# A change to a kernel

A Trainium2 kernel in raw Bass. Each change is traced through the code before it is run; then its result is given, and at the end why.

## The inputs

The reference program's inputs, by name, type and shape:

~~~text
x: float32 [4, 256, 128]
ctx_1024: float32 [4, 512, 128]
L0_attn_position_embeddings: float32 [25, 128]
L0_attn_Wq: float32 [128, 128]
L0_attn_Wk: float32 [128, 128]
L0_attn_Wv: float32 [128, 128]
L0_attn_Wpost: float32 [128, 128]
L0_attn_Wrel: float32 [128, 128]
L0_attn_per_dim_scale: float32 [16]
L0_xattn_cos: float32 [512, 32]
L0_xattn_sin: float32 [512, 32]
L0_xattn_ln_lat_g: float32 [128]
L0_xattn_ln_lat_b: float32 [128]
L0_xattn_ln_ctx_g: float32 [128]
L0_xattn_ln_ctx_b: float32 [128]
L0_xattn_Wq: float32 [128, 1024]
L0_xattn_Wkv: float32 [128, 2048]
L0_xattn_Wo: float32 [1024, 128]
L0_xattn_bo: float32 [128]
L0_ffn_P_w: float32 [64, 128]
L0_ffn_U1: float32 [12, 64]
L0_ffn_U2: float32 [12, 64]
L0_ffn_U3: float32 [12, 64]
L0_ffn_W1: float32 [12, 512, 128]
L0_ffn_W2: float32 [12, 128, 512]
L0_ffn_b2: float32 [12, 128]
~~~

## The kernel

This version passes the check below. Parts that the changes do not touch are left out, as marked.

~~~python
from contextlib import ExitStack
import numpy as np
import concourse.bass as bass
from concourse import mybir
P = 128
BANK = 512
F32 = mybir.dt.float32
F32R = mybir.dt.float32r
ALU = mybir.AluOpType
ACT = mybir.ActivationFunctionType
AX_X = mybir.AxisListType.X
def decoder_layer(nc, x, ctx_in, pos, a_wq, a_wk, a_wv, a_wpost, a_wrel, a_pds,
                  rope_cos, rope_sin, lat_g, lat_b, ctx_g, ctx_b, x_wq, x_wkv, x_wo, x_bo,
                  f_pw, f_u1, f_u2, f_u3, f_w1, f_w2, f_b2, out):
    B, S, D = x.shape
    NT = B * S // P
    TPB = S // P
    HALF_TOK = B * S // 2
    EPS = 1e-5
    HA, CH, PAST = 8, 12, 12
    DA = D // HA
    CTX = CH + PAST
    NPOS = pos.shape[0]
    NB = -(-S // CH)
    SPAD = PAST + NB * CH
    G = 4
    GK = G * CTX
    Q_SCALE = DA ** -0.5 / float(np.log(2))
    K_SCALE = float(np.log(1 + np.e) / np.log(2))
    CAP = 50.0
    VG = 4
    NV = B * NB // VG
    VRING = B * NB // 2
    SC = ctx_in.shape[1]
    KC = SC // P
    NCT = B * KC
    HX, DX = 16, 64
    HG = 8
    NG = B * HX // HG
    STEPS = B * HX
    GC = HG * DX
    QH = 4
    NQ = B * HX // QH
    NPAIR = B * HX // 2
    PPB = HX // 2
    GP = HG // 2
    KH = KC // 2
    ERING = 4
    X_SCALE = DX ** -0.5
    E_LO, E_HI = float(np.exp(-11.0)), float(np.exp(11.0))
    UNITS = 2 * KC
    K_LEAD, V_LEAD = 2 * KC - 1, KC
    CHK = HX * DX // P
    NE, HID = f_w1.shape[0], f_w1.shape[1]
    HC = HID // P
    DADDR = f_pw.shape[0]
    NR, TOPK = 3, 3
    FILL = 8 - TOPK
    LOWEST, TAKEN = -3.0e38, 3.0e38
    RING = 4
    REST = 32
    SPLIT = REST + NE
    EG = BANK // D
    NEG = NE // EG
    assert B == 4 and S == 256 and D == P and SC == BANK and GC == BANK and VRING % VG == 0 and NPOS == CTX + 1
    with ExitStack() as ctx:
        def sb(name, shape, dt=F32, where=ctx):
            return where.enter_context(nc.sbuf_tensor(name, shape, dt))
        def sem(name):
            return ctx.enter_context(nc.semaphore(name))
        bd_dram = nc.dram_tensor("bd_dram", [CH, NPOS * G, B * 2 * NB], F32, kind="Internal").ap()
        psum = ctx.enter_context(nc.psum_tensor("psum", [P, 8, BANK], F32))
        def local_bank(b):
            return 7 - b
        def bank(i, parts=P):
            return psum[0:parts, i, :]
        ident = sb("ident", [P, P])
        mask8 = sb("mask8", [P, HA])
        mask4 = sb("mask4", [P, G])
        mask_kg = sb("mask_kg", [GK, G])
        mask_v = sb("mask_v", [GK, G, DA])
        neghalf = sb("neghalf", [P, NCT])
        x_sb = sb("x_sb", [P, NT, D])
        xn = sb("xn", [P, NT, D])
        LN_X, LN_C, LN_1, LN_2, LN_F = 0, NT, NT + NCT, NT + NCT + 2, NT + NCT + 2 * NT
        NSTAT = LN_F + NT
# ... lines 87 to 94 left out
        cross = ExitStack()
        ctx_sb = sb("ctx_sb", [P, NCT, D], F32, cross)
        ctx_f = sb("ctx_f", [P, SC], F32, cross)
        ctx_hi = sb("ctx_hi", [P, 2, SC], F32R, cross)
        ctx_lo = sb("ctx_lo", [P, 2, SC], F32R, cross)
        raw = sb("raw", [P, 2, GC], F32, cross)
        rope_a = sb("rope_a", [P, 2, GC], F32, cross)
        rope_b = sb("rope_b", [P, 2, GC], F32, cross)
        wkv_hi = sb("wkv_hi", [P, 2 * HX * DX], F32R, cross)
        wkv_lo = sb("wkv_lo", [P, 2 * HX * DX], F32R, cross)
        cos_sb = sb("cos_sb", [P, KC, DX // 2], F32, cross)
        sin_sb = sb("sin_sb", [P, KC, 2, DX // 2], F32, cross)
        k_rot = [sb("k_rot0", [P, KC, GC], F32, cross)]
        v_sb = [sb("v_sb0", [P, KC, HG, DX], F32, cross)]
        wq_hi = sb("wq_hi", [P, HX * DX], F32R, cross)
        wq_lo = sb("wq_lo", [P, HX * DX], F32R, cross)
        first = ExitStack()
        qM = sb("qM", [P, B, 2, S], F32, first)
        kM = sb("kM", [P, B, SPAD, G], F32, first)
        bd = sb("bd", [GK, CH, B, 2, NB], F32, first)
        xT4 = sb("xT4", [P, B, SPAD, G], F32, first)
        aw = sb("aw", [P, 5, D], F32, first)
# ... lines 117 to 132 left out
        first.close()
        second = ExitStack()
        lat_f = sb("lat_f", [P, BANK], F32, second)
        lat_hi = sb("lat_hi", [P, B * S], F32R, second)
        lat_lo = sb("lat_lo", [P, B * S], F32R, second)
        q_t = sb("q_t", [P, 2, QH // 2, S], F32, second)
        kT = sb("kT", [P, 3, SC], F32, second)
        e_sb = sb("e_sb", [P, ERING, 2, KH, S], F32, second)
        k_rot.append(sb("k_rot1", [P, KC, GC], F32, second))
        v_sb.append(sb("v_sb1", [P, KC, HG, DX], F32, second))
        e_part = sb("e_part", [P, 2, 2, 2, S], F32, second)
        rden = sb("rden", [P, 2, S], F32, second)
        o_t = sb("o_t", [P, 2, PPB, S], F32, second)
        second.close()
        cross.close()
        third = ExitStack()
        w_raw = sb("w_raw", [P, RING, HC, P], F32, third)
# ... lines 150 to 180 left out
        NAMES = """ld_x0 ld_x1 ld_aw ld_pos ld_pds pds_done ld_ctx0 ld_ctx1 ld_ctx2 ld_ctx3 ld_raw0 ld_raw1 ld_rope
# ... lines 182 to 184 left out
            capped_done prob_done sum_ps oa_ps rec_done oT_done ya_ps x1_done w_hi_done w_lo_done ctxn_done sin_done
            ct_ps ctx_f_done ctx_hi_done ctx_lo_done unit_ps rope_done v_done
            xn1_done lat_in_done lat_ps lat_f_done lat_hi_done lat_lo_done bo_added             k_rot_done misc_ps misc_read score_ps exp_done
            clip_done part_done es_done pv_ps den_ps rden_done ox_done tail_ps x2_done ld_w0 ld_w1 ld_w2 ld_w3
            ld_pw ld_u ld_b2 wt_ps wt_hi_done wt_lo_done rt_ps rt_done fn_done fT_ps fT_done addr_ps addr_done z_ps
            z_done fill_done top_done top3_done zr_done chosen_done zsh_done ez_done wsel_done zsum_done zrec_done
            dw_done pick_done spread_done dw1_ps dw1_hi_done dw1_lo_done dw3_ps dw3_done spread_ps xe_done
            xeT_hi_done xeT_lo_done h_ps h_f_done h_hi_done h_lo_done y_ps y_done bias_ps bias_done x3_done""".split()
        s = {n: sem(n) for n in NAMES}
        block = ctx.enter_context(nc.Block())
        W_ORDER = (0, 2, 1, 3, 4, 5)
        UNIT = [("k", n) for n in range(KC)] + [("v", n) for n in range(KC)] + [("k", n) for n in range(KC, K_LEAD)]
        UNIT_BANK = [3 - m % 2 for m in range(UNITS)] + [5, 7, 4]
        ROUND_VALUES, ROUND_KEYS = {}, {}
        for r in range(NPAIR):
            if r + V_LEAD < NG * KC:
                ROUND_VALUES[r] = len(UNIT)
                UNIT.append(("v", r + V_LEAD))
            if r + K_LEAD < NG * KC:
                ROUND_KEYS[r] = len(UNIT)
                UNIT.append(("k", r + K_LEAD))
        UNIT_BANK += [5] * (len(UNIT) - len(UNIT_BANK))
        def bank_before(m):
            n = m - 1
            while n >= 0 and UNIT_BANK[n] != UNIT_BANK[m]:
                n -= 1
            return n
        LATENT_ROUNDS = (1, 2, 3)
        CONTEXT_ROUND = {0: 1, PPB - 2: 2, 2 * PPB - 2: 3}
# ... lines 214 to 217 left out
        MISC_BANK = 6
        MISC = [("keys", 0), ("queries", 0), ("keys", 1), ("keys", 2)]
# ... lines 220 to 228 left out
        MISC_NO = {what: n for n, what in enumerate(MISC)}
        def pv_bank(p):
            return 4 if p % 2 == 0 else 7
        FREED = STEPS - HG + 1
        ROUTE = {"weights": FREED, "tokens": FREED + 1, "address": FREED + 2, "scores": FREED + 3,
                 "chosen": FREED + 4, "softmax": FREED + 5, "turn": FREED + 6}
        NORM_ROUND = (B - 1) * PPB - 1
        ROUTE_2 = {"tokens": 3, "address": 4, "scores": 5, "chosen": 6, "softmax": 7, "turn": 8}
        HIDDEN = {NE: [(0, range(0, HC // 2))], NE + 1: [(0, range(HC // 2, HC))], 2 * NE - 1: [(1, range(HC))]}
        BIAS = {1: ("turn", 0), 2: ("product", 0), 9: ("turn", 1), 10: ("product", 1)}
        @block.sync
        def _(sp):
# ... lines 241 to 243 left out
            def load_context(b):
                sp.dma_start(ctx_sb[:, KC * b:KC * b + KC, :], ctx_in[b].rearrange("(t p) d -> p t d", p=P)).then_inc(s[f"ld_ctx{b}"], 16)
# ... lines 246 to 269 left out
            sp.dma_start(wo_sb[:, :, :], x_wo.rearrange("(c p) n -> p c n", p=P)).then_inc(s["ld_wo"], 16)
            sp.wait_ge(s["unit_ps"], len(UNIT))
            sp.wait_ge(s["k_rot_done"], NG * KC)
            sp.wait_ge(s["pv_ps"], STEPS - HG)
            sp.dma_start(pw_sb[:, :], f_pw).then_inc(s["ld_pw"], 16)
            for i, u in enumerate((f_u1, f_u2, f_u3)):
# ... lines 276 to 288 left out
        def _(pool):
            count = [0]
            def link(ins):
                count[0] += 1
                ins.then_inc(s["chain_pool"], 1)
                pool.wait_ge(s["chain_pool"], count[0])
            def rstd_of(lo, n):
                pool.wait_ge(s["mv_done"], lo + n)
                link(pool.tensor_scalar(veps[:, lo:lo + n], mv[:, lo:lo + n, 1], EPS, None, ALU.add))
                pool.tensor_tensor(rstd[:, lo:lo + n], veps[:, lo:lo + n], neghalf[:, 0:n], ALU.pow).then_inc(s["rstd_done"], 1)
# ... lines 299 to 316 left out
            pool.wait_ge(s["consts"], 7)
            pool.memset(bd_raw[:, :, :, :, NB - 1], 0.0).then_inc(s["consts"], 1)
            pool.memset(ones[:, :], 1.0).then_inc(s["consts"], 1)
            rstd_of(LN_X, NT // 2)
            rstd_of(LN_X + NT // 2, NT // 2)
            rstd_of(LN_C, KC)
            def weight_rest(n):
                pool.wait_ge(s["w_hi_done"], n + 1)
                c = W_ORDER[n]
                if c < 4:
                    cols = slice(c * GC, (c + 1) * GC)
                    pool.tensor_tensor(wkv_lo[:, cols], raw[:, n % 2, :], wkv_hi[:, cols].bitcast(F32), ALU.subtract).then_inc(s["w_lo_done"], 1)
                else:
                    cols = slice((c - 4) * GC, (c - 3) * GC)
                    pool.tensor_tensor(wq_lo[:, cols], raw[:, n % 2, :], wq_hi[:, cols].bitcast(F32), ALU.subtract).then_inc(s["w_lo_done"], 1)
            def key_sum(k):
                g, t = divmod(k, KC)
                pool.wait_ge(s["rope_done"], k + 1)
                if g >= 2:
                    pool.wait_ge(s["misc_ps"], MISC_NO["keys", GP * (g - 1) - 1] + 1)
                pool.tensor_tensor(k_rot[g % 2][:, t, :], rope_a[:, k % 2, :], rope_b[:, k % 2, :], ALU.add).then_inc(s["k_rot_done"], 1)
            def weights_summed(i):
                p, half = divmod(i, 2)
                pool.wait_ge(s["clip_done"], i + 1)
                if half == 0 and p >= 2:
                    pool.wait_ge(s["den_ps"], p - 1)
                pool.tensor_tensor(e_part[:, p % 2, half, :, :], e_sb[:, i % ERING, :, 0, :], e_sb[:, i % ERING, :, 1, :], ALU.add)\
                    .then_inc(s["part_done"], 1)
            def halves_summed(p):
                pool.wait_ge(s["part_done"], 2 * p + 2)
                pool.tensor_tensor(e_part[:, p % 2, 0, :, :], e_part[:, p % 2, 0, :, :], e_part[:, p % 2, 1, :, :], ALU.add)\
                    .then_inc(s["es_done"], 1)
            for n in range(4):
                weight_rest(n)
            for k in range(KC):
                key_sum(k)
            for n in range(4, 6):
                weight_rest(n)
            for b in range(1, B):
                rstd_of(LN_C + KC * b, KC)
            rstd_of(LN_1, NT // 2)
            rstd_of(LN_1 + NT // 2, NT // 2)
            def token_rest(n):
                pool.wait_ge(s["xeT_hi_done"], n + 1)
                if n >= 3:
                    pool.wait_ge(s["h_ps"], n - 2)
                pool.tensor_tensor(xeT_lo[:, n % 3, :], xeT[:, n % 2, :], xeT_hi[:, n % 3, :].bitcast(F32), ALU.subtract)\
                    .then_inc(s["xeT_lo_done"], 1)
            for k in range(KC, K_LEAD):
                key_sum(k)
            weights_summed(0)
            weights_summed(1)
            halves_summed(0)
            for r in range(NPAIR):
                if r == LATENT_ROUNDS[0]:
                    rstd_of(LN_1 + NT, NT // 2)
# ... lines 373 to 395 left out
        def _(act):
# ... lines 397 to 400 left out
            def weight_hi(n):
                act.wait_ge(s[f"ld_raw{n % 2}"], 16 * (n // 2 + 1))
                c = W_ORDER[n]
                if c < 4:
                    act.activation(wkv_hi[:, c * GC:(c + 1) * GC], raw[:, n % 2, :], ACT.Copy).then_inc(s["w_hi_done"], 1)
                else:
                    act.activation(wq_hi[:, (c - 4) * GC:(c - 3) * GC], raw[:, n % 2, :], ACT.Copy).then_inc(s["w_hi_done"], 1)
            act.wait_ge(s["absneg_done"], 1)
            act.activation(pds[:, 2:3], pds[:, 1:2], ACT.Exp).then_inc(s["chain_act"], 1)
            act.wait_ge(s["chain_act"], 1)
            act.activation(pds[:, 2:3], pds[:, 2:3], ACT.Ln, bias=1.0).then_inc(s["softplus_done"], 1)
            act.wait_ge(s["awT_ps"], 1)
            act.activation(awT[:, 0:4, :].rearrange("p a b -> p (a b)"), bank(0), ACT.Copy).then_inc(s["awT_done"], 1)
            act.wait_ge(s["awT_ps"], 2)
            act.activation(awT[:, 4, :], psum[:, 1, 0:D], ACT.Copy).then_inc(s["awT_done"], 1)
            act.activation(posT[:, :], psum[:, 1, D:D + NPOS], ACT.Copy).then_inc(s["awT_done"], 1)
            for j in range(2):
                act.wait_ge(s["xT_ps"], j + 1)
                act.activation(xT[:, 2 * j:2 * j + 2, :], bank(2 + j).rearrange("p (a b) -> p a b", a=2), ACT.Copy).then_inc(s["xT_done"], 1)
            act.wait_ge(s["consts"], 3)
            def replicate(b):
                act.wait_ge(s["xT_done"], b // 2 + 1)
                act.activation(xT4[:, b, PAST:PAST + S, :], xT[:, b, :, None].to_broadcast([P, S, G]), ACT.Copy).then_inc(s["xT4_done"], 1)
# ... lines 424 to 446 left out
            def context_f(b):
                if b >= 1:
                    act.wait_ge(s["ctx_lo_done"], b)
                act.activation(ctx_f[:, :], bank(3 if b == 0 else MISC_BANK), ACT.Identity, scale=affine[:, 2:3], bias=affine[:, 3:4])\
                   .then_inc(s["misc_read" if b else "ctx_f_done"], 1)
                if b:
                    act.wait_ge(s["misc_read"], MISC_NO["context", b] + 1)
                else:
                    act.wait_ge(s["ctx_f_done"], 1)
                act.activation(ctx_hi[:, b % 2, :], ctx_f[:, :], ACT.Copy).then_inc(s["ctx_hi_done"], 1)
# ... lines 457 to 460 left out
            for b in range(2, B):
                replicate(b)
            def value_unit(m):
                g, t = divmod(UNIT[m][1], KC)
                act.wait_ge(s["unit_ps"], m + 1)
                if g >= 2:
                    act.wait_ge(s["pv_ps"], HG * (g - 1))
                act.activation(v_sb[g % 2][:, t, :, :], bank(UNIT_BANK[m]).rearrange("p (h d) -> p h d", d=DX),
                               ACT.Copy).then_inc(s["v_done"], 1)
            def local_softmax(b):
                act.wait_ge(s["added_done"], 2 * (b + 1))
                at = logits[:, b % 2, :, :]
                act.activation(at, at, ACT.Tanh, scale=1.0 / CAP).then_inc(s["capped_done"], 1)
                act.wait_ge(s["capped_done"], b + 1)
                act.activation(pr[:, b, :, :], at, ACT.Exp, scale=CAP).then_inc(s["prob_done"], 1)
# ... lines 476 to 483 left out
            def latents_f(pair):
                if pair:
                    act.wait_ge(s["lat_lo_done"], pair)
                else:
                    act.wait_ge(s["logit_ps"], B)
                act.activation(lat_f[:, :], bank(MISC_BANK if pair else 1), ACT.Identity, scale=affine[:, 0:1], bias=affine[:, 1:2])\
                   .then_inc(s["misc_read" if pair else "lat_f_done"], 1)
                if pair:
                    act.wait_ge(s["misc_read"], MISC_NO["latents", 1] + 1)
                else:
                    act.wait_ge(s["lat_f_done"], 1)
                act.activation(lat_hi[:, pair * HALF_TOK:(pair + 1) * HALF_TOK], lat_f[:, :], ACT.Copy).then_inc(s["lat_hi_done"], 1)
            act.wait_ge(s["lat_ps"], 1)
            latents_f(0)
            def misc_wait(what):
                act.wait_ge(s["misc_ps"], MISC_NO[what] + 1)
            def keys_turned(p):
                misc_wait(("keys", p))
                if p >= 3:
                    act.wait_ge(s["score_ps"], 2 * (p - 2))
                act.activation(kT[:, p % 3, :], bank(MISC_BANK), ACT.Copy).then_inc(s["misc_read"], 1)
            def queries_out(j):
                misc_wait(("queries", j))
                if j >= 2:
                    act.wait_ge(s["score_ps"], QH * (j - 1))
                act.activation(q_t[:, j % 2, :, :], bank(MISC_BANK).rearrange("p (a t) -> p a t", t=S), ACT.Copy).then_inc(s["misc_read"], 1)
            def exponent(i):
                act.wait_ge(s["score_ps"], i + 1)
                if i >= ERING:
                    act.wait_ge(s["pv_ps"], i - ERING + 1)
                    act.wait_ge(s["part_done"], i - ERING + 1)
                a = 2 * (i % 2)
                act.activation(e_sb[:, i % ERING, :, :, :].rearrange("p a k t -> p (a k t)"),
                               psum[:, a:a + 2, :].rearrange("p a b -> p (a b)"), ACT.Exp, scale=X_SCALE).then_inc(s["exp_done"], 1)
            def weights_hi(n):
                act.wait_ge(s["wt_ps"], n + 1)
                ps = bank(6).rearrange("p (c q) -> p c q", q=P)
                dst = w1T_hi[:, n, :, :] if n < NE else w2T_hi[:, :, n - NE, :]
                act.activation(dst, ps, ACT.Copy).then_inc(s["wt_hi_done"], 1)
            def tokens_hi(n):
                act.wait_ge(s["xe_done"], n + 1)
                if n >= 3:
                    act.wait_ge(s["h_ps"], n - 2)
                act.activation(xeT_hi[:, n % 3, :], xeT[:, n % 2, :], ACT.Copy).then_inc(s["xeT_hi_done"], 1)
            def route(half, stage, at):
                if stage == "tokens":
                    act.wait_ge(s["fT_ps"], half + 1)
                    act.activation(xnT[:, half, :], bank(at), ACT.Copy).then_inc(s["fT_done"], 1)
                elif stage == "address":
                    act.wait_ge(s["addr_ps"], half + 1)
                    act.activation(addrT[:, :], bank(at, DADDR), ACT.Copy).then_inc(s["addr_done"], 1)
                elif stage == "chosen":
                    act.wait_ge(s["zsh_done"], half + 1)
                    act.activation(ez[:, :, :], zsh[:, :, :], ACT.Exp).then_inc(s["ez_done"], 1)
                elif stage == "turn":
                    act.wait_ge(s["dw1_ps"], half + 1)
                    if half == 0:
                        act.wait_ge(s["fill_done"], 3)
                    act.activation(dw1T[0:NE, half, :], bank(at, NE), ACT.Copy).then_inc(s["dw1_hi_done"], 1)
            def route_2(n):
                for stage in ROUTE_2:
                    if ROUTE_2[stage] == n:
                        route(1, stage, 7)
# ... lines 547 to 552 left out
            def route_1(i):
                if i == ROUTE["weights"]:
                    act.wait_ge(s["rt_ps"], 1)
                    act.activation(pwT[:, :], psum[:, 5, 0:DADDR], ACT.Copy).then_inc(s["rt_done"], 1)
                    act.activation(uT[:, :], psum[0:DADDR, 5, P:P + NR * NE], ACT.Copy).then_inc(s["rt_done"], 1)
                for stage in ROUTE:
                    if ROUTE[stage] == i:
                        route(0, stage, 5)
# ... lines 561 to 581 left out
            for n in range(2 * NE):
# ... lines 583 to 586 left out
                if n in BIAS and BIAS[n][0] == "turn":
                    half = BIAS[n][1]
                    act.wait_ge(s["dw3_ps"], half + 1)
                    act.activation(dw3T[:, :], bank(7, NE), ACT.Copy).then_inc(s["dw3_done"], 1)
                route_2(n)
                if n % NE == NE - 1:
                    half = n // NE
                    for c in range(HC):
                        act.wait_ge(s["h_ps"], n + 1)
                        if half:
                            act.wait_ge(s["h_lo_done"], c + 1)
                        act.activation(h_f[:, c, :], bank(c), ACT.Gelu).then_inc(s["h_f_done"], 1)
                for half, chunks in HIDDEN.get(n, []):
                    for c in chunks:
# ... lines 601 to 603 left out
        def _(pe):
# ... lines 605 to 619 left out
            for w, at, ps in ((0, 7, "q_ps"), (1, 5, "k_ps")):
                for j in range(2):
                    pe.wait_ge(s["xT_done"], j + 1)
                    pe.matmul(bank(at - j), awT[:, w, :], xT[:, 2 * j:2 * j + 2, :], start=True, stop=True).then_inc(s[ps], 1)
            def window(n):
                u, i = divmod(n, VG)
                if i == 0 and u >= 3:
                    pe.wait_ge(s["vbd_done"], u - 2)
                if i == 0 and u == 8:
                    pe.wait_ge(s["v_done"], KC)
                b, m = divmod(n, NB)
                pe.wait_ge(s["xT4_done"], b + 1)
                mm = pe.matmul(psum[0:GK, u % 3, i * D:(i + 1) * D],
                               xT4[:, b, CH * m:CH * m + CTX, :].rearrange("p t g -> p (t g)"), awT[:, 2, :], start=True, stop=True)
                if i == VG - 1:
                    mm.then_inc(s["vwin_ps"], 1)
            def turn_context(b, at, done):
                pe.wait_ge(s["ctxn_done"], KC * (b + 1))
                for t in range(KC):
                    mm = pe.transpose(psum[:, at, t * P:(t + 1) * P], ctx_sb[:, KC * b + t, :], ident[:, :])
                mm.then_inc(s[done], 1)
            def unit(m, parts=range(3)):
                kind, n = UNIT[m]
                g, t = divmod(n, KC)
                b, hg = divmod(g, HX // HG)
                wc = (0 if kind == "k" else HX * DX) + hg * GC
                if 0 in parts:
                    before = bank_before(m)
                    if before >= 0:
                        pe.wait_ge(s["rope_done" if UNIT[before][0] == "k" else "v_done"], UNIT[before][1] + 1)
                    elif m == 1:
                        pe.wait_ge(s["vbd_done"], 6)
                    pe.wait_ge(s["ctx_lo_done"], b + 1)
                    if g < 2:
                        pe.wait_ge(s["w_lo_done"], W_ORDER.index(wc // GC) + 1)
                o = bank(UNIT_BANK[m])
                hi, lo = (c[:, b % 2, t * P:(t + 1) * P] for c in (ctx_hi, ctx_lo))
                for part in parts:
                    c, w_ = ((hi, wkv_hi), (hi, wkv_lo), (lo, wkv_hi))[part]
                    mm = pe.matmul(o, c, w_[:, wc:wc + GC], start=(part == 0), stop=(part == 2))
                if 2 in parts:
                    mm.then_inc(s["unit_ps"], 1)
            def relative(b):
                pe.wait_ge(s["qM_done"], 2 * (b // 2 + 1))
                if b >= 2:
                    pe.wait_ge(s["kM_done"], G * (b - 1))
                else:
                    pe.wait_ge(s["qM_done"], 2 * (b + 1))
                pe.matmul(psum[0:NPOS * G, local_bank(b), :], relM[:, :, :].rearrange("p n g -> p (n g)"),
                          qM[:, b, :, :], start=True, stop=True).then_inc(s["bd_ps"], 1)
            def local_logits(b):
                pe.wait_ge(s["bd_raw_done"], 2 * (b + 1))
                out3 = bank(local_bank(b), GK).rearrange("p (h t) -> p h t", h=2)
                for n in range(NB):
                    e = min(CH * (n + 1), S)
                    mm = pe.matmul(out3[:, :, CH * n:e], kM[:, b, CH * n:CH * n + CTX, :].rearrange("p t g -> p (t g)"),
                                   qM[:, b, :, CH * n:e], start=True, stop=True)
                    for k in range(6):
                        if n == (2 * k + 1) * NB // 12:
                            unit(2 * b + k // 3, [k % 3])
                mm.then_inc(s["logit_ps"], 1)
            def local_values(b, between):
# ... lines 682 to 684 left out
                else:
                    pe.wait_ge(s["v_done"], KC)
                for half in range(2):
                    r = slice(64 * half, 64 * half + 64)
# ... lines 689 to 692 left out
                for n in range(NB):
                    bn = NB * b + n
                    e = min(CH * (n + 1), S)
                    pe.wait_ge(s["vbd_done"], bn // VG + 1)
                    for half in range(2):
                        r = slice(64 * half, 64 * half + 64)
                        mm = pe.matmul(psum[r, local_bank(b), CH * n:e], vbd[:, bn % VRING, r], pr[:, b, half, CH * n:e], start=True, stop=True)
                    if n == NB - 1:
                        mm.then_inc(s["oa_ps"], 1)
                    for what, arg in between[n * len(between) // NB:(n + 1) * len(between) // NB]:
                        if what == "window":
                            window(arg)
                        elif what == "project":
                            local_project(arg)
                        elif what == "latents":
                            pe.wait_ge(s["vbd_done"], NV - 2)
                            turn_latents(0, 1, "lat_ps")
                        elif what == "keys":
                            if arg == 0:
                                pe.wait_ge(s["x1_done"], 2 * TPB)
# ... lines 713 to 715 left out
            def local_project(b):
                pe.wait_ge(s["oT_done"], b + 1)
                for i in range(TPB):
                    t = TPB * b + i
                    mm = pe.matmul(psum[:, local_bank(b), i * D:(i + 1) * D], oT[:, t * P:(t + 1) * P], awT[:, 3, :], start=True, stop=True)
                mm.then_inc(s["ya_ps"], 1)
            def turn_latents(pair, at, done):
                for i in range(4):
                    t = 4 * pair + i
                    pe.wait_ge(s["lat_in_done"], t + 1)
                    mm = pe.transpose(psum[:, at, i * P:(i + 1) * P], xn[:, t, :], ident[:, :])
                mm.then_inc(s[done], 1)
            def misc_free(what):
                if MISC_NO[what]:
                    pe.wait_ge(s["misc_read"], MISC_NO[what])
            def turn_keys(p):
                g, h = divmod(p, GP)
                pe.wait_ge(s["k_rot_done"], KC * (g + 1))
                misc_free(("keys", p))
                for t in range(KC):
                    mm = pe.transpose(psum[:, MISC_BANK, t * P:(t + 1) * P], k_rot[g % 2][:, t, h * P:(h + 1) * P], ident[:, :])
                mm.then_inc(s["misc_ps"], 1)
            def queries(j):
                b, four = divmod(j, HX // QH)
                pe.wait_ge(s["lat_lo_done"], b // 2 + 1)
                if b == 0:
                    pe.wait_ge(s["w_lo_done"], 5 + QH * four // HG)
                misc_free(("queries", j))
                toks = slice(b * S, (b + 1) * S)
# ... lines 745 to 770 left out
            LATE = B * NB - 2 * VG
# ... lines 772 to 778 left out
            def scores(i):
                p, half = divmod(i, 2)
                j = p // 2
                if half == 0:
                    pe.wait_ge(s["misc_read"], max(MISC_NO["keys", p], MISC_NO["queries", j]) + 1)
                if i >= 2:
                    pe.wait_ge(s["exp_done"], i - 1)
                for t in range(KH):
                    kt = KH * half + t
                    for a in range(2):
                        rows = slice(DX * a, DX * a + DX)
                        mm = pe.matmul(psum[:, 2 * (i % 2) + a, t * S:(t + 1) * S], kT[rows, p % 3, kt * P:(kt + 1) * P],
                                       q_t[rows, j % 2, p % 2, :], start=True, stop=True)
                mm.then_inc(s["score_ps"], 1)
            def weigh_values(i):
                p, half = divmod(i, 2)
                g, pp = divmod(p, GP)
                pe.wait_ge(s["clip_done"], i + 1)
                pe.wait_ge(s["v_done"], KC * (g + 1))
                if half == 0 and p >= 2:
                    pe.wait_ge(s["ox_done"], p - 1)
                elif half == 0:
                    pe.wait_ge(s["rope_done"], K_LEAD - p)
                for t in range(KH):
                    kt = KH * half + t
                    for a in range(2):
                        mm = pe.matmul(psum[DX * a:DX * a + DX, pv_bank(p), 0:S], v_sb[g % 2][:, kt, 2 * pp + a, :],
                                       e_sb[:, i % ERING, a, t, :], start=(kt == 0), stop=(kt == KC - 1))
                mm.then_inc(s["pv_ps"], 1)
            def sum_weights(p):
                pe.wait_ge(s["es_done"], p + 1)
                if p == 0:
                    pe.wait_ge(s["consts"], 9)
                for a in range(2):
                    mm = pe.matmul(psum[DX * a:DX * a + DX, pv_bank(p), S:2 * S], ones[:, :], e_part[:, p % 2, 0, a, :],
                                   start=True, stop=True)
                mm.then_inc(s["den_ps"], 1)
            def project(b, t, o):
                pe.wait_ge(s["ld_wo"], 16)
                pe.wait_ge(s["ox_done"], PPB * (b + 1))
                for c in range(CHK):
                    mm = pe.matmul(o, o_t[:, b % 2, c, t * P:(t + 1) * P], wo_sb[:, c, :], start=(c == 0), stop=(c == CHK - 1))
                return mm
            pe.wait_ge(s["vbd_done"], NV)
            pe.wait_ge(s["lat_f_done"], 1)
            local_project(B - 1)
            pe.wait_ge(s["x1_done"], NT - TPB)
            scores(0)
            unit(UNITS)
            pe.wait_ge(s["rec_done"], B)
            pe.wait_ge(s["x1_done"], NT)
            scores(1)
            for m in range(UNITS + 1, UNITS + K_LEAD - KC):
                unit(m)
            def turn_weights(n):
                pe.wait_ge(s[f"ld_w{n % RING}"], 16 * (n // RING + 1))
                if n:
                    pe.wait_ge(s["wt_lo_done"], n)
                for c in range(HC):
                    mm = pe.transpose(psum[:, 6, c * P:(c + 1) * P], w_raw[:, n % RING, c, :], ident[:, :])
                mm.then_inc(s["wt_ps"], 1)
            def spread_weights(n):
                half, e = divmod(n, NE)
                pe.wait_ge(s["dw1_lo_done"], half + 1)
                if n == 0:
                    pe.wait_ge(s["spread_done"], 1)
                elif n == 1:
                    pe.wait_ge(s["ox_done"], NPAIR - 1)
                else:
                    pe.wait_ge(s["xe_done"], n - 1)
                pe.matmul(bank(5 - n % 2), spread[:, e, :], dw1T[:, half, :], start=True, stop=True).then_inc(s["spread_ps"], 1)
            def route(half, stage, at):
                if stage == "tokens":
# ... lines 852 to 858 left out
                elif stage == "address":
                    pe.wait_ge(s["fT_done"], half + 1)
                    pe.matmul(bank(at, DADDR), pwT[:, :], xnT[:, half, :], start=True, stop=True).then_inc(s["addr_ps"], 1)
                elif stage == "scores":
                    pe.wait_ge(s["addr_done"], half + 1)
# ... lines 864 to 871 left out
            def route_1(i):
                if i == ROUTE["weights"]:
                    pe.wait_ge(s["v_done"], NG * KC)
                    pe.wait_ge(s["ld_pw"], 16)
                    pe.wait_ge(s["ld_u"], 48)
                    pe.transpose(psum[:, 5, 0:DADDR], pw_sb[:, :], ident[0:DADDR, 0:DADDR])
                    pe.transpose(psum[0:DADDR, 5, P:P + NR * NE], u_sb[:, :], ident[0:NR * NE, 0:NR * NE]).then_inc(s["rt_ps"], 1)
                if i == ROUTE["tokens"]:
                    pe.wait_ge(s["rt_done"], 2)
                for stage in ROUTE:
                    if ROUTE[stage] == i:
                        route(0, stage, 5)
# ... lines 884 to 981 left out
        def _(dve):
            count = [0]
            def link(ins):
                count[0] += 1
                ins.then_inc(s["chain_dve"], 1)
                dve.wait_ge(s["chain_dve"], count[0])
            def statistics(src, lo):
                n = len(src)
                for i, t in enumerate(src):
                    dve.bn_stats(stats[:, lo + i, :], t).then_inc(s["stats_done"], 1)
                dve.wait_ge(s["stats_done"], lo + n)
                for i in range(n):
                    dve.bn_aggr(mv[:, lo + i, :], stats[:, lo + i, :]).then_inc(s["mv_done"], 1)
            def normalize(out_, in_, slot):
                return dve.tensor_scalar(out_, in_, mv[:, slot, 0:1], rstd[:, slot:slot + 1], ALU.subtract, ALU.mult)
            def first_statistics(half):
                dve.wait_ge(s[f"ld_x{half}"], 16)
                statistics([x_sb[:, NT // 2 * half + t, :] for t in range(NT // 2)], LN_X + NT // 2 * half)
            def first_normalize(half):
                dve.wait_ge(s["rstd_done"], half + 1)
                for t in range(NT // 2 * half, NT // 2 * (half + 1)):
                    normalize(xn[:, t, :], x_sb[:, t, :], LN_X + t).then_inc(s["xn_done"], 1)
# ... lines 1004 to 1013 left out
            first_normalize(1)
            dve.tensor_reduce(mask_kg[:, :], ident[0:GK, 0:GK].rearrange("p (k g) -> p g k", g=G), AX_X, ALU.add).then_inc(s["mask_done"], 1)
            dve.wait_ge(s["mask_done"], 1)
            dve.tensor_copy(mask_v[:, :, :], mask_kg[:, :, None].to_broadcast([GK, G, DA])).then_inc(s["mask_done"], 1)
            def context_statistics(b):
                dve.wait_ge(s[f"ld_ctx{b}"], 16)
                statistics([ctx_sb[:, KC * b + t, :] for t in range(KC)], LN_C + KC * b)
            def context_normalize(b):
                dve.wait_ge(s["rstd_done"], 3 + b)
                for t in range(KC):
                    ct = KC * b + t
                    normalize(ctx_sb[:, ct, :], ctx_sb[:, ct, :], LN_C + ct).then_inc(s["ctxn_done"], 1)
# ... lines 1026 to 1035 left out
            def values_masked(u):
                dve.wait_ge(s["vwin_ps"], u + 1)
                if VG * u >= VRING:
                    dve.wait_ge(s["oa_ps"], (VG * (u + 1) - 1 - VRING) // NB + 1)
                at = VG * u % VRING
                dve.tensor_tensor(vbd[:, at:at + VG, :].rearrange("p n (h e) -> p (n h) e", h=2),
                                  bank(u % 3, GK).rearrange("p (n e) -> p n e", e=G * DA),
                                  mask_v[:, :, :].rearrange("p g d -> p (g d)")[:, None, :].to_broadcast([GK, 2 * VG, G * DA]),
                                  ALU.mult).then_inc(s["vbd_done"], 1)
            def context_lo(b):
                dve.wait_ge(s["ctx_hi_done"], b + 1)
                dve.tensor_tensor(ctx_lo[:, b % 2, :], ctx_f[:, :], ctx_hi[:, b % 2, :].bitcast(F32), ALU.subtract).then_inc(s["ctx_lo_done"], 1)
            def key_unit(m):
                k = UNIT[m][1]
                t = k % KC
                dve.wait_ge(s["unit_ps"], m + 1)
                if k >= 2:
                    dve.wait_ge(s["k_rot_done"], k - 1)
                ps = bank(UNIT_BANK[m])
                dve.tensor_tensor(rope_a[:, k % 2, :].rearrange("p (h d) -> p h d", d=DX // 2), ps.rearrange("p (h d) -> p h d", d=DX // 2),
                                  cos_sb[:, t, None, :].to_broadcast([P, 2 * HG, DX // 2]), ALU.mult)
                ph = ps.rearrange("p (h a d) -> p h a d", a=2, d=DX // 2)
                bh = rope_b[:, k % 2, :].rearrange("p (h a d) -> p h a d", a=2, d=DX // 2)
                for a in range(2):
                    ins = dve.tensor_tensor(bh[:, :, a, :], ph[:, :, 1 - a, :],
                                            sin_sb[:, t, a, None, :].to_broadcast([P, HG, DX // 2]), ALU.mult)
                ins.then_inc(s["rope_done"], 1)
            for j in range(2):
                dve.wait_ge(s["k_ps"], j + 1)
# ... lines 1065 to 1099 left out
            def local_reciprocal(b):
                dve.wait_ge(s["sum_ps"], b + 1)
                if b:
                    dve.wait_ge(s["oT_done"], b)
                dve.reciprocal(rec[:, :], psum[:, 3, 0:S]).then_inc(s["rec_done"], 1)
            def local_normalize(b):
                dve.wait_ge(s["oa_ps"], b + 1)
                dve.wait_ge(s["rec_done"], b + 1)
                dve.tensor_tensor(oT[:, S * b:S * (b + 1)], psum[:, local_bank(b), 0:S], rec[:, :], ALU.mult).then_inc(s["oT_done"], 1)
            def local_residual(b):
                dve.wait_ge(s["ya_ps"], b + 1)
                for i in range(TPB):
                    t = TPB * b + i
                    dve.tensor_tensor(x_sb[:, t, :], psum[:, local_bank(b), i * D:(i + 1) * D], x_sb[:, t, :], ALU.add).then_inc(s["x1_done"], 1)
                dve.wait_ge(s["x1_done"], TPB * (b + 1))
# ... lines 1115 to 1130 left out
            def output_bias(pair):
                dve.wait_ge(s["ld_bo"], 16)
                for t in range(4 * pair, 4 * pair + 4):
                    dve.tensor_tensor(x_sb[:, t, :], x_sb[:, t, :], bo_all[:, :], ALU.add).then_inc(s["bo_added"], 1)
            def latents_lo(pair):
                dve.wait_ge(s["lat_hi_done"], pair + 1)
                toks = slice(pair * HALF_TOK, (pair + 1) * HALF_TOK)
                dve.tensor_tensor(lat_lo[:, toks], lat_f[:, :], lat_hi[:, toks].bitcast(F32), ALU.subtract).then_inc(s["lat_lo_done"], 1)
            local_reciprocal(0)
            for u in range(6, 11):
                values_masked(u)
            local_normalize(0)
            local_reciprocal(1)
            for u in range(11, 14):
                values_masked(u)
            local_residual(0)
            for u in range(14, 16):
                values_masked(u)
            context_normalize(1)
            local_normalize(1)
            local_reciprocal(2)
            for u in range(16, 18):
                values_masked(u)
            local_residual(1)
            latents(0, 0)
            values_masked(18)
            values_masked(19)
            latents(0, 1)
            local_normalize(2)
# ... lines 1160 to 1165 left out
            def clip(i):
                dve.wait_ge(s["exp_done"], i + 1)
                e = e_sb[:, i % ERING, :, :, :].rearrange("p a k t -> p (a k t)")
                dve.tensor_scalar(e, e, E_LO, E_HI, ALU.max, ALU.min).then_inc(s["clip_done"], 1)
            def divide(p):
                b, hp = divmod(p, PPB)
                dve.wait_ge(s["den_ps"], p + 1)
                if p >= 2:
                    dve.wait_ge(s["ox_done"], p - 1)
                dve.reciprocal(rden[:, p % 2, :], psum[:, pv_bank(p), S:2 * S]).then_inc(s["rden_done"], 1)
                dve.wait_ge(s["rden_done"], p + 1)
                if hp == 0 and b >= 2:
                    dve.wait_ge(s["misc_ps"], MISC_NO["project", b - 2, TPB - 1] + 1)
                dve.tensor_tensor(o_t[:, b % 2, hp, :], psum[:, pv_bank(p), 0:S], rden[:, p % 2, :], ALU.mult).then_inc(s["ox_done"], 1)
            def add_projected(what):
                _, b, t = what
                tile = TPB * b + t
                dve.wait_ge(s["misc_ps"], MISC_NO[what] + 1)
                dve.tensor_tensor(x_sb[:, tile, :], psum[:, MISC_BANK, 0:D], x_sb[:, tile, :], ALU.add)\
                   .then_inc(s["misc_read"], 1)
            def weights_lo(n):
                dve.wait_ge(s["wt_hi_done"], n + 1)
                ps = bank(6).rearrange("p (c q) -> p c q", q=P)
                hi, lo = (w1T_hi[:, n, :, :], w1T_lo[:, n, :, :]) if n < NE else (w2T_hi[:, :, n - NE, :], w2T_lo[:, :, n - NE, :])
                dve.tensor_tensor(lo, ps, hi.bitcast(F32), ALU.subtract).then_inc(s["wt_lo_done"], 1)
            def expert_tokens(n):
                dve.wait_ge(s["spread_ps"], n + 1)
                if n >= 2:
                    dve.wait_ge(s["xeT_lo_done"], n - 1)
                dve.tensor_tensor(xeT[:, n % 2, :], bank(5 - n % 2), xnT[:, n // NE, :], ALU.mult).then_inc(s["xe_done"], 1)
            def final_norm(half, part):
                if part == 0:
                    if half:
                        dve.wait_ge(s["x2_done"], TPB)
                    else:
                        dve.wait_ge(s["misc_read"], MISC_NO["project", 1, TPB - 1] + 1)
                    statistics([x_sb[:, 4 * half + i, :] for i in range(4)], LN_F + 4 * half)
                else:
                    dve.wait_ge(s["rstd_done"], 2 + B + 4 + half + 1)
                    for i in range(4):
                        t = 4 * half + i
                        normalize(xn[:, t, :], x_sb[:, t, :], LN_F + t).then_inc(s["fn_done"], 1)
# ... lines 1208 to 1234 left out
            def route_softmax(half):
                dve.wait_ge(s["chosen_done"], half + 1)
                dve.wait_ge(s["ez_done"], half + 1)
                dve.tensor_tensor(chosen[:, :, :], chosen[:, :, :], ez[:, :, :], ALU.mult).then_inc(s["wsel_done"], 1)
                dve.wait_ge(s["wsel_done"], half + 1)
                dve.tensor_reduce(zsum[:, :], chosen[:, :, :], AX_X, ALU.add).then_inc(s["zsum_done"], 1)
                dve.wait_ge(s["zsum_done"], half + 1)
                dve.reciprocal(zsum[:, :], zsum[:, :]).then_inc(s["zrec_done"], 1)
                dve.wait_ge(s["zrec_done"], half + 1)
                dve.tensor_tensor(dw[:, half, :, :, :].rearrange("p i r e -> p (i r) e"), chosen[:, :, :],
                                  zsum[:, :, None].to_broadcast([P, 4 * NR, NE]), ALU.mult).then_inc(s["dw_done"], 1)
            def bias_add(half):
                dve.wait_ge(s["bias_ps"], half + 1)
                for i in range(4):
                    t = 4 * half + i
                    dve.tensor_tensor(x_sb[:, t, :], psum[:, 7, i * D:(i + 1) * D], x_sb[:, t, :], ALU.add).then_inc(s["bias_done"], 1)
            def hidden_lo(half, chunks):
                for c in chunks:
                    dve.wait_ge(s["h_hi_done"], half * HC + c + 1)
                    dve.tensor_tensor(h_lo[:, half, c, :], h_f[:, c, :], h_hi[:, half, c, :].bitcast(F32), ALU.subtract)\
                       .then_inc(s["h_lo_done"], 1)
            local_normalize(3)
            local_residual(3)
            clip(0)
            key_unit(UNITS)
            clip(1)
            for m in range(UNITS + 1, UNITS + K_LEAD - KC):
                key_unit(m)
            beside = {0: (output_bias, 0), 1: (context_normalize, 2), 4: (output_bias, 1), 5: (context_normalize, 3)}
            def route_1(i):
                for stage in ROUTE:
                    if ROUTE[stage] == i:
                        route(0, stage, 5)
            for r in range(NPAIR):
# ... lines 1269 to 1335 left out
_INS = ["x", "ctx_1024", "L0_attn_position_embeddings", "L0_attn_Wq", "L0_attn_Wk", "L0_attn_Wv",
# ... lines 1337 to 1340 left out
_OUTS = [((4, 256, 128), "float32")]
def kernel(**inputs):
# ... lines 1343 to 1348 left out
    for name in _INS:
        a = _np.ascontiguousarray(inputs[name])
        arrays[f"in_{name}_dram"] = a
        args.append(nc.dram_tensor(f"in_{name}_dram", a.shape, _mybir.dt.from_np(a.dtype), kind="ExternalInput").ap())
    for i, (shape, dtype) in enumerate(_OUTS):
        dt = _mybir.dt.from_np(_np.dtype(dtype))
        args.append(nc.dram_tensor(f"out_{i}_dram", shape, dt, kind="ExternalOutput").ap())
# ... lines 1356 to 1359 left out
~~~

## The check

Each version is built for the chip and then run in the instruction-level simulator with its race detector on. The run must end, and the outputs must be finite and agree with the reference within bounds. A version can fail by a data race, a semaphore race, a deadlock, NaN or inf, wrong values, a read of memory that it has not written, or a refusal by the build. The simulator fills memory that was never written with NaN and refuses most reads of bytes that still belong to an earlier tile. The race detector takes semaphore waits and drains, with what follows from them, as order. Queue order serves between TensorE's matmuls and transposes, except in the row-tile case below; on another engine it does not order a compute instruction's write after an earlier compute instruction's read, whatever the distance. It also counts as data races, when nothing orders them, two engines on one PSUM bank and 32-partition quadrant, reads included; two matmuls from different row tiles of one tiling mode into one bank and quadrant; and two Pool instructions in which different Q7 cores both read or both write the same 16 partitions, the cores being counted from each operand's start partition. A wait on an engine's compute instruction covers its earlier compute instructions. Most reads of SBUF or PSUM bytes last written under another tensor's name are refused, padding included.

## Change 1, to the kernel above

~~~diff
--- before.py
+++ after.py
@@ -72,6 +72,9 @@
         psum = ctx.enter_context(nc.psum_tensor("psum", [P, 8, BANK], F32))
         def local_bank(b):
             return 7 - b
+        EARLY = 8
+        def window_bank(u):
+            return u % 3 if u < EARLY else u % 2
         def bank(i, parts=P):
             return psum[0:parts, i, :]
         ident = sb("ident", [P, P])
@@ -104,8 +107,8 @@
         wkv_lo = sb("wkv_lo", [P, 2 * HX * DX], F32R, cross)
         cos_sb = sb("cos_sb", [P, KC, DX // 2], F32, cross)
         sin_sb = sb("sin_sb", [P, KC, 2, DX // 2], F32, cross)
-        k_rot = [sb("k_rot0", [P, KC, GC], F32, cross)]
-        v_sb = [sb("v_sb0", [P, KC, HG, DX], F32, cross)]
+        k_rot = [sb(f"k_rot{i}", [P, KC, GC], F32, cross) for i in range(2)]
+        v_sb = [sb(f"v_sb{i}", [P, KC, HG, DX], F32, cross) for i in range(2)]
         wq_hi = sb("wq_hi", [P, HX * DX], F32R, cross)
         wq_lo = sb("wq_lo", [P, HX * DX], F32R, cross)
         first = ExitStack()
@@ -138,8 +141,6 @@
         q_t = sb("q_t", [P, 2, QH // 2, S], F32, second)
         kT = sb("kT", [P, 3, SC], F32, second)
         e_sb = sb("e_sb", [P, ERING, 2, KH, S], F32, second)
-        k_rot.append(sb("k_rot1", [P, KC, GC], F32, second))
-        v_sb.append(sb("v_sb1", [P, KC, HG, DX], F32, second))
         e_part = sb("e_part", [P, 2, 2, 2, S], F32, second)
         rden = sb("rden", [P, 2, S], F32, second)
         o_t = sb("o_t", [P, 2, PPB, S], F32, second)
@@ -193,14 +194,14 @@
         s = {n: sem(n) for n in NAMES}
         block = ctx.enter_context(nc.Block())
         W_ORDER = (0, 2, 1, 3, 4, 5)
-        UNIT = [("k", n) for n in range(KC)] + [("v", n) for n in range(KC)] + [("k", n) for n in range(KC, K_LEAD)]
-        UNIT_BANK = [3 - m % 2 for m in range(UNITS)] + [5, 7, 4]
+        UNIT = [(kind, KC * g + n) for g in range(2) for kind in "kv" for n in range(KC)]
+        UNIT_BANK = [3 - m % 2 for m in range(UNITS)] + [2] * UNITS
         ROUND_VALUES, ROUND_KEYS = {}, {}
         for r in range(NPAIR):
-            if r + V_LEAD < NG * KC:
+            if UNITS <= r + V_LEAD < NG * KC:
                 ROUND_VALUES[r] = len(UNIT)
                 UNIT.append(("v", r + V_LEAD))
-            if r + K_LEAD < NG * KC:
+            if UNITS <= r + K_LEAD < NG * KC:
                 ROUND_KEYS[r] = len(UNIT)
                 UNIT.append(("k", r + K_LEAD))
         UNIT_BANK += [5] * (len(UNIT) - len(UNIT_BANK))
@@ -362,7 +363,7 @@
                     pool.wait_ge(s["h_ps"], n - 2)
                 pool.tensor_tensor(xeT_lo[:, n % 3, :], xeT[:, n % 2, :], xeT_hi[:, n % 3, :].bitcast(F32), ALU.subtract)\
                     .then_inc(s["xeT_lo_done"], 1)
-            for k in range(KC, K_LEAD):
+            for k in range(KC, UNITS):
                 key_sum(k)
             weights_summed(0)
             weights_summed(1)
@@ -493,6 +494,8 @@
                 else:
                     act.wait_ge(s["lat_f_done"], 1)
                 act.activation(lat_hi[:, pair * HALF_TOK:(pair + 1) * HALF_TOK], lat_f[:, :], ACT.Copy).then_inc(s["lat_hi_done"], 1)
+            for m in range(UNITS + KC, 2 * UNITS):
+                value_unit(m)
             act.wait_ge(s["lat_ps"], 1)
             latents_f(0)
             def misc_wait(what):
@@ -623,13 +626,13 @@
                     pe.matmul(bank(at - j), awT[:, w, :], xT[:, 2 * j:2 * j + 2, :], start=True, stop=True).then_inc(s[ps], 1)
             def window(n):
                 u, i = divmod(n, VG)
-                if i == 0 and u >= 3:
+                if i == 0 and u >= EARLY:
+                    pe.wait_ge(s["vbd_done"], u - 1)
+                elif i == 0 and u >= 3:
                     pe.wait_ge(s["vbd_done"], u - 2)
-                if i == 0 and u == 8:
-                    pe.wait_ge(s["v_done"], KC)
                 b, m = divmod(n, NB)
                 pe.wait_ge(s["xT4_done"], b + 1)
-                mm = pe.matmul(psum[0:GK, u % 3, i * D:(i + 1) * D],
+                mm = pe.matmul(psum[0:GK, window_bank(u), i * D:(i + 1) * D],
                                xT4[:, b, CH * m:CH * m + CTX, :].rearrange("p t g -> p (t g)"), awT[:, 2, :], start=True, stop=True)
                 if i == VG - 1:
                     mm.then_inc(s["vwin_ps"], 1)
@@ -699,6 +702,9 @@
                         mm = pe.matmul(psum[r, local_bank(b), CH * n:e], vbd[:, bn % VRING, r], pr[:, b, half, CH * n:e], start=True, stop=True)
                     if n == NB - 1:
                         mm.then_inc(s["oa_ps"], 1)
+                    for k in range(6):
+                        if n == (6 * (k // 3) + 3) * NB // 12:
+                            unit(UNITS + 2 * b + k // 3, [k % 3])
                     for what, arg in between[n * len(between) // NB:(n + 1) * len(between) // NB]:
                         if what == "window":
                             window(arg)
@@ -797,8 +803,6 @@
                 pe.wait_ge(s["v_done"], KC * (g + 1))
                 if half == 0 and p >= 2:
                     pe.wait_ge(s["ox_done"], p - 1)
-                elif half == 0:
-                    pe.wait_ge(s["rope_done"], K_LEAD - p)
                 for t in range(KH):
                     kt = KH * half + t
                     for a in range(2):
@@ -823,13 +827,11 @@
             pe.wait_ge(s["lat_f_done"], 1)
             local_project(B - 1)
             pe.wait_ge(s["x1_done"], NT - TPB)
+            pe.wait_ge(s["v_done"], UNITS)
             scores(0)
-            unit(UNITS)
             pe.wait_ge(s["rec_done"], B)
             pe.wait_ge(s["x1_done"], NT)
             scores(1)
-            for m in range(UNITS + 1, UNITS + K_LEAD - KC):
-                unit(m)
             def turn_weights(n):
                 pe.wait_ge(s[f"ld_w{n % RING}"], 16 * (n // RING + 1))
                 if n:
@@ -1039,7 +1041,7 @@
                     dve.wait_ge(s["oa_ps"], (VG * (u + 1) - 1 - VRING) // NB + 1)
                 at = VG * u % VRING
                 dve.tensor_tensor(vbd[:, at:at + VG, :].rearrange("p n (h e) -> p (n h) e", h=2),
-                                  bank(u % 3, GK).rearrange("p (n e) -> p n e", e=G * DA),
+                                  bank(window_bank(u), GK).rearrange("p (n e) -> p n e", e=G * DA),
                                   mask_v[:, :, :].rearrange("p g d -> p (g d)")[:, None, :].to_broadcast([GK, 2 * VG, G * DA]),
                                   ALU.mult).then_inc(s["vbd_done"], 1)
             def context_lo(b):
@@ -1137,15 +1139,22 @@
                 toks = slice(pair * HALF_TOK, (pair + 1) * HALF_TOK)
                 dve.tensor_tensor(lat_lo[:, toks], lat_f[:, :], lat_hi[:, toks].bitcast(F32), ALU.subtract).then_inc(s["lat_lo_done"], 1)
             local_reciprocal(0)
-            for u in range(6, 11):
+            for u in range(6, 9):
                 values_masked(u)
+            key_unit(UNITS)
+            for u in range(9, 11):
+                values_masked(u)
+            key_unit(UNITS + 1)
             local_normalize(0)
             local_reciprocal(1)
-            for u in range(11, 14):
+            for u in range(11, 13):
                 values_masked(u)
+            key_unit(UNITS + 2)
+            values_masked(13)
             local_residual(0)
             for u in range(14, 16):
                 values_masked(u)
+            key_unit(UNITS + 3)
             context_normalize(1)
             local_normalize(1)
             local_reciprocal(2)
@@ -1256,10 +1265,7 @@
             local_normalize(3)
             local_residual(3)
             clip(0)
-            key_unit(UNITS)
             clip(1)
-            for m in range(UNITS + 1, UNITS + K_LEAD - KC):
-                key_unit(m)
             beside = {0: (output_bias, 0), 1: (context_normalize, 2), 4: (output_bias, 1), 5: (context_normalize, 3)}
             def route_1(i):
                 for stage in ROUTE:
~~~

### Trace

1. The hunks in order.
 - `window_bank(u)` with `EARLY = 8` affects PSUM banks 0, 1 and 2.
 - `k_rot1` and `v_sb1` move from `second` to `cross`.
 - `UNIT` and `UNIT_BANK` put units 8..15 in bank 2, with new round filters.
 - Pool: `key_sum` runs over 4..7 before the rounds.
 - ACT: `value_unit(12..15)` comes before `latents_f(0)`.
 - PE: `window` has new waits and banks, and units 8..15 are issued inside `local_values`.
 - PE: the `rope_done` wait leaves `weigh_values`, and `v_done >= UNITS` is added before `scores(0)`.
 - DVE: `values_masked` reads `window_bank(u)`, and key units 8..11 are interleaved earlier.

2. The constants are NB = 22, NV = 88/4 = 22, KC = 4, UNITS = 8, K_LEAD = 7, V_LEAD = 4. `UNIT` holds k0-3, v0-3, k4-7, v4-7. The first `ROUND_KEYS` entry is r = 1 (7+1 = 8) and gets unit 16. The first `ROUND_VALUES` entry is r = 4. The last key is r = 24 (k31) and the last value is r = 27 (v31). No unit is lost or doubled. Key sums 0..7 run before the rounds, which agrees with k8 starting the round units.

3. Is bank 2 safe for unit 8? `bank_before(8)` is 7, which is v3, so the wait is `v_done >= 4`. Unit 9 waits `rope_done >= 5`, unit 12 waits `rope_done >= 8`, and unit 13 waits `v_done >= 5`. The last window in bank 2 is u = 5, and unit 1 had already waited `vbd_done >= 6`. Before `scores(1)` writes bank 2, `v_done >= 8` covers unit 15. Bank 2 closes.

4. Do the weights exist for units 8..15? For keys, wc = 512, column group 1, so `W_ORDER.index(1)+1` = 3. For values, group 3 gives 4. Pool runs `weight_rest(0..3)` before any `key_sum`, so both counts arrive. `ctx_lo_done >= 1` is for b = 0.

5. Are the removed bank waits needed? `elif half == 0: ... K_LEAD - p` guarded banks 4 and 7 against units 9 and 10. Those units now use bank 2. The local uses of 4 and 7 end at `x1_done >= NT`, which is waited before `scores(1)`. Unit 16 is the first in bank 5, and by then that same wait has passed. This closes.

6. The window banks, by hand. u = 7: bank 1, previous user u = 4, wait `vbd_done >= 5`. u = 8: bank 0, previous user u = 6, wait 7. u = 9: bank 1, previous user u = 7, wait 8. u = 20: bank 0, previous user u = 18, wait 19. u = 21: bank 1, previous user u = 19, wait 20. Among windows alone every overwrite is ordered behind the DVE read.

7. What else uses bank 1? The latents branch does: `pe.wait_ge(s["vbd_done"], NV - 2)` followed by `turn_latents(0, 1, "lat_ps")`. The wait value is 20, so masking of u = 0..19 is complete. Before the change u = 20 had bank 20%3 = 2 and u = 21 had bank 21%3 = 0, so u = 19 was the last window in bank 1 and 20 sufficed. Now 21%2 = 1, so window group 21 (windows 84..87) also lives in bank 1. The wait was not changed.

8. Which order does PE issue them in? The `between` lists are in omitted lines, so both orders are taken.
 - Windows 84..87 first: `turn_latents` writes bank 1 after `vbd_done >= 20`, but `values_masked(21)` raises the count to 22. By that wait alone DVE's `bank(window_bank(21), GK)` read is not ordered before the transposes. The `lat_in_done >= 4` wait may supply that order: where DVE raises it is in the omitted lines.
 - Latents first: ACT's `latents_f(0)` reads `bank(1)`, and `window(84)` waits only `vbd_done >= 20` and `xT4_done >= 4`. The `lat_f_done >= 1` wait on PE stands after the local loops, next to `vbd_done >= NV`. These waits alone do not keep PE from writing bank 1 while ACT is reading it.

9. Could another wait rescue the second order? `queries(0)` waits `lat_lo_done >= 1`, which follows `latents_f(0)`. ACT now runs `value_unit(12..15)` before that, and unit 15 is issued in `local_values(3)` at n = 9*22//12 = 16. `local_values(3)` needs u = 21 at bn = 84, that is n = 18. Placed before n = 16, `queries(0)` would stop PE for ever, because PE would wait on ACT and ACT on a unit that PE has not issued. The placement is in the omitted part, so a deadlock stays possible but is not shown. The normal reading is that windows 80..87 are issued well before n = 18.

10. Does the hardware forgive the overlap? The Trainium skill's PSUM page says two engines on one bank and quadrant at once raise `PSUM_COLLISION`, with no arbitration. Both accesses include quadrant 0, and GK = 96 rows reach quadrants 0..2. The check counts such a pair as a race when nothing orders it.

11. SBUF. The move adds 8192 + 8192 bytes beside `first`. The printed `cross` tensors now come to 89600 bytes and the printed `first` tensors to 54528. The rest of `first` is omitted (`vbd` alone is 44*128*4 = 22528), so no total can be formed; a refusal for space is possible.

12. Aliasing with `third`. Within `cross`, `k_rot1` now takes bytes 56832..65023 and `v_sb1` takes 73216..81407. Both are live in the last group (g = 7), past `pv_ps >= STEPS - HG`, which is what the third-phase loads wait for. Which third tensor lies there is omitted. This is a second possible race, and it stays open.

13. Weighing. Units, weights, window-to-window order and bank 2 hold. The stale `NV - 2` guard alone does not: group 21 moved into bank 1. Space and a PE/ACT deadlock rank below, because they depend on unprinted lines. The forecast is a data race on PSUM bank 1 around the latent transposes and the last window group.

Verdict before the run: it fails with a data race (chance of passing: 10 in 100).

### Result

The version deadlocked.

~~~text
DeadlockException: Deadlock detected!
simulate(): machine quiescent with 24 timeline(s) still parked — deadlock:
  core 0 I-1862: parked on SemWait { wait: SyncWait { sync_type: semaphore, id: 165, ant_name: Some("rope_done"), wait_mode: sem_ge_imm, wait_value: Some(7), wait_reg: None }, receive_overhead_ns: 12 }
  core 0 I-228: parked on SemWait { wait: SyncWait { sync_type: semaphore, id: 124, ant_name: Some("mv_done"), wait_mode: sem_ge_imm, wait_value: Some(28), wait_reg: None }, receive_overhead_ns: 35 }
  core 0 I-4816: parked on SemWait { wait: SyncWait { sync_type: semaphore, id: 174, ant_name: Some("k_rot_done"), wait_mode: sem_ge_imm, wait_value: Some(5), wait_reg: None }, receive_overhead_ns: 7 }
[cut]
~~~

## Trying a fix

Three lines form one ring. k_rot_done >= 5 is `key_unit(UNITS + 2)` on DVE (k = 6, k - 1). The fifth key sum, `key_sum(4)`, stands on Pool behind `rstd_of(LN_1, NT // 2)`, whose wait is mv_done >= 24 + 4 = 28. DVE's statistics for it follow the blocked unit. The change put key units before those statistics, but left Pool's sums behind them. Sums 4 to 6 must precede LN_1; their rope counts all arrive by unit 10. Sum 7 may stay, as unit 11 needs only k_rot_done >= 6. Step 8's doubt about bank 1 is met too: group 21 takes bank 7, whose last batch 0 read precedes `values_masked(19)` on DVE.

~~~diff
--- before.py
+++ after.py
@@ -75,5 +75,5 @@
         EARLY = 8
         def window_bank(u):
-            return u % 3 if u < EARLY else u % 2
+            return u % 3 if u < EARLY else local_bank(0) if u == NV - 1 else u % 2
         def bank(i, parts=P):
             return psum[0:parts, i, :]
@@ -356,4 +356,6 @@
             for b in range(1, B):
                 rstd_of(LN_C + KC * b, KC)
+            for k in range(KC, UNITS - 1):
+                key_sum(k)
             rstd_of(LN_1, NT // 2)
             rstd_of(LN_1 + NT // 2, NT // 2)
@@ -364,6 +366,5 @@
                 pool.tensor_tensor(xeT_lo[:, n % 3, :], xeT[:, n % 2, :], xeT_hi[:, n % 3, :].bitcast(F32), ALU.subtract)\
                     .then_inc(s["xeT_lo_done"], 1)
-            for k in range(KC, UNITS):
-                key_sum(k)
+            key_sum(UNITS - 1)
             weights_summed(0)
             weights_summed(1)
~~~

Sums 4 to 6 now need only rope counts 5 to 7, so unit 10 gets its k_rot_done and DVE goes on to the LN_1 statistics. Window 84 keeps its wait for 20 masks, which covers the batch 0 residual in bank 7, and `vbd_done >= NV` precedes the next use. Left open: `queries(0)` ahead of unit 15, a deadlock, and third-phase tensors over `k_rot1` or `v_sb1`, a race. Both rest on omitted lines and weigh noticeably. Chance of passing: 62 in 100.

The patched version passed the check.

The pass confirms the ring and its cure. "Three lines form one ring" counts one too many: DVE's wait for `k_rot_done` and Pool's wait for `mv_done` close it by themselves, and PE's `rope_done >= 7` is only held up behind the blocked `key_unit(UNITS + 2)`. The calls that make the LN_1 statistics are in left-out lines. The patch runs the sums in time and loosens no wait; the patched version was not run on a chip. "Sums 4 to 6 must precede LN_1" is too strong: unit 11's count of 6 ends at sum 5, so sum 6 could have stayed behind. The bank 7 hunk has no part in curing the ring. It gives up no part of the change. Placing DVE's key units after `local_residual(1)` alone would not be a cure: PE issues unit 11 inside `local_values(1)`, and its wait for `rope_done >= 7` would hold back the `oa_ps` count that `local_normalize(1)` waits for.

## Why change 1 failed

An engine takes its instructions in program order, so a Pool sum whose own inputs are ready still stands behind every earlier Pool wait. Before change 1, `key_unit(UNITS)` and the later key units ran after `local_residual(3)`, so the same Pool order was harmless.

A chip would hang too (not run): the code's semaphore waits cannot be met, and the Trainium skill's "Debugging Trainium Hangs" lists unsatisfiable waits as a cause.

The trace in hindsight. Step 2 closed the key sums with "Key sums 0..7 run before the rounds", checking the count but not their position after `rstd_of(LN_1, ...)`. No step walked the DVE hunk that places `key_unit(UNITS + 2)` ahead of `local_residual(0)`, nor its wait `k_rot_done` >= k - 1. Both are printed.

Step 9 named a deadlock, but a different one: PE against ACT through `queries(0)`. Step 13 ranked that low, and the patched version did not meet it.

The bank 1 race of steps 7 and 8 is not there: `turn_latents` waits for `lat_in_done`, and `latents(0, 2)`, which raises it, stands on DVE after `values_masked(21)`. The first run ended in the deadlock, and the patched version had moved group 21 to bank 7. The patched version built with both moved buffers and met no race there, against the doubts of steps 11 and 12. Step 11 also counted `vbd` in `first`, though its declaration is not printed.

To carry over. When a consumer's work is moved earlier on one engine and it waits on a ring drained by another engine, find the drain's place in that engine's queue and work out every wait standing before it, since one of them may need work behind the moved instruction.
